# Relation table: both matmul operands extended to 128 partitions, with a cleared upper half

A Trainium2 kernel in raw Bass, reviewed for correctness before it was run.

## The reference

~~~python
import numpy as np
import jax
import jax.numpy as jnp
def _softmax(x, axis=-1):
    return jax.nn.softmax(x, axis=axis)
def _gelu(x):
    return jax.nn.gelu(x, approximate=True)
def _silu(x):
    return jax.nn.silu(x)
def _sigmoid(x):
    return jax.nn.sigmoid(x)
def _layernorm(x, axis=-1, eps=1e-05):
    m = jnp.mean(x, axis=axis, keepdims=True)
    v = jnp.var(x, axis=axis, keepdims=True)
    return (x - m) / jnp.sqrt(v + eps)
def _scatter_add(tgt, idx, src, axis=0):
    return tgt.at[idx].add(src)
def _segment_sum(src, seg, n):
    return jax.ops.segment_sum(src, seg, n)
kernel_name = 'mk_gnn_preln_d4_gnn_r8_b00188'
def setup_inputs(seed: int=0):
    np.random.seed(seed)
    _w = jnp.asarray
    def _rec_inputs():
        import jax
        import jax.numpy as jnp
        _gk = jax.random.key(seed)
        x = -0.0005121 + 1.001 * jax.random.normal(jax.random.fold_in(_gk, 1), (6250, 64), jnp.float32)
        src = jax.random.randint(jax.random.fold_in(_gk, 2), (200000,), 0, 6250, jnp.int32)
        dst = jnp.minimum((6250 * jax.random.uniform(jax.random.fold_in(_gk, 3), (200000,)) ** 2.0).astype(jnp.int32), 49999)
        _o = jnp.argsort(dst, stable=True)
        src = src[_o]
        dst = dst[_o]
        edge_attr_64 = -5.3897e-05 + 0.999841 * jax.random.normal(jax.random.fold_in(_gk, 13), (200000, 64), jnp.float32)
        edge_type_24 = jax.random.randint(jax.random.fold_in(_gk, 15), (200000,), 0, 24, jnp.int32)
        return (x, src, dst, edge_attr_64, edge_type_24)
    x, src, dst, edge_attr_64, edge_type_24 = _rec_inputs()
    def _L0_gnn_setup():
        import jax, jax.numpy as jnp
        import numpy as np
        N_NODES = 6250
        N_EDGES = 50000
        DIM = 64
        HEADS = 4
        BN_EPS = 1e-05
        def glorot(key, shape, fan_in, fan_out):
            std = np.sqrt(6.0 / (fan_in + fan_out))
            return jax.random.uniform(key, shape, jnp.float32, -std, std)
        def segment_softmax(a, seg, num_segments):
            m = jax.ops.segment_max(a, seg, num_segments=num_segments)
            e = jnp.exp(a - m[seg])
            s = jax.ops.segment_sum(e, seg, num_segments=num_segments)
            return e / (s[seg] + 1e-16)
        key = jax.random.key(seed)
        ks = jax.random.split(key, 6)
        x = jax.random.normal(ks[0], (N_NODES, DIM), jnp.float32)
        edge_attr = jax.random.normal(ks[1], (N_EDGES, DIM), jnp.float32)
        edge_index = jax.random.randint(ks[2], (2, N_EDGES), 0, N_NODES, jnp.int64)
        W = glorot(ks[3], (2 * DIM, HEADS * DIM), 2 * DIM, HEADS * DIM)
        att = glorot(ks[4], (1, HEADS, 2 * DIM), 2 * DIM, 1)
        bias = jnp.zeros((DIM,), jnp.float32)
        bn_gamma = jnp.ones((HEADS,), jnp.float32)
        bn_beta = jnp.zeros((HEADS,), jnp.float32)
        return {'x': x, 'edge_attr': edge_attr, 'W': W, 'att': att, 'bias': bias, 'bn_gamma': bn_gamma, 'bn_beta': bn_beta, 'edge_index': edge_index}
    _L0_gnn_all = _L0_gnn_setup()
    _L0_gnn_in = {k: v for k, v in _L0_gnn_all.items() if k in ('W', 'att', 'bias', 'bn_gamma', 'bn_beta')}
    del _L0_gnn_all
    def _L1_gnn_setup():
        import jax, jax.numpy as jnp
        import numpy as np
        N_NODES = 12500
        key = jax.random.key(seed)
        k1, k2 = jax.random.split(key)
        x = jax.random.normal(k1, (N_NODES, 64), dtype=jnp.float32)
        edge_index = jax.random.randint(k2, (2, 200000), 0, N_NODES, dtype=jnp.int64)
        return {'x': x, 'edge_index': edge_index}
    _L1_gnn_all = _L1_gnn_setup()
    _L1_gnn_in = {k: v for k, v in _L1_gnn_all.items() if k in ()}
    del _L1_gnn_all
    def _L2_gnn_setup():
        import jax, jax.numpy as jnp
        import numpy as np
        N_NODES = 12500
        N_EDGES = 150000
        HDIM = 64
        NUM_RELS = 24
        def _rel_graph_conv(h, src, dst, rel, W):
            n = h.shape[0]
            hw = jnp.einsum('nd,rdh->nrh', h, W)
            msgs = hw[src, rel]
            agg = jax.ops.segment_sum(msgs, dst, num_segments=n)
            deg = jax.ops.segment_sum(jnp.ones((src.shape[0],), h.dtype), dst, num_segments=n)
            agg = agg / jnp.maximum(deg, 1.0)[:, None]
            return jax.nn.relu(agg)
        key = jax.random.key(seed)
        k1, k2, k3, k4, k5, k6 = jax.random.split(key, 6)
        scale = 1.0 / np.sqrt(HDIM)
        return {'h': jax.random.normal(k1, (N_NODES, HDIM), dtype=jnp.float32), 'src': jax.random.randint(k2, (N_EDGES,), 0, N_NODES, dtype=jnp.int64) if jax.config.jax_enable_x64 else jax.random.randint(k2, (N_EDGES,), 0, N_NODES, dtype=jnp.int32), 'dst': jax.random.randint(k3, (N_EDGES,), 0, N_NODES, dtype=jnp.int32), 'rel': jax.random.randint(k4, (N_EDGES,), 0, NUM_RELS, dtype=jnp.int32), 'W1': jax.random.normal(k5, (NUM_RELS, HDIM, HDIM), dtype=jnp.float32) * scale, 'W2': jax.random.normal(k6, (NUM_RELS, HDIM, HDIM), dtype=jnp.float32) * scale}
    _L2_gnn_all = _L2_gnn_setup()
    _L2_gnn_in = {k: v for k, v in _L2_gnn_all.items() if k in ('W1', 'W2')}
    del _L2_gnn_all
    def _L3_gnn_setup():
        import jax, jax.numpy as jnp
        import numpy as np
        N = 8192
        E = 131072
        DIN = 64
        DOUT = 64
        def _linear(x, W, b):
            return x @ W.T + b
        def _mean_agg(h, norm, src, dst, n_nodes):
            msg = (h * norm)[src]
            summed = jax.ops.segment_sum(msg, dst, num_segments=n_nodes)
            deg = jax.ops.segment_sum(jnp.ones((dst.shape[0],), h.dtype), dst, num_segments=n_nodes)
            return summed / jnp.maximum(deg, 1.0)[:, None]
        key = jax.random.key(seed)
        ks = jax.random.split(key, 16)
        inp = {'feat': jax.random.normal(ks[0], (N, DIN), dtype=jnp.float32), 'norm': jax.random.uniform(ks[1], (N, 1), dtype=jnp.float32), 'src': jax.random.randint(ks[2], (E,), 0, N, dtype=jnp.int32), 'dst': jax.random.randint(ks[3], (E,), 0, N, dtype=jnp.int32)}
        s = 0.05
        inp['W_self'] = jax.random.normal(ks[4], (DOUT, DIN)) * s
        inp['b_self'] = jnp.zeros((DOUT,), jnp.float32)
        inp['W_self_high'] = jax.random.normal(ks[5], (DOUT, DIN)) * s
        inp['b_self_high'] = jnp.zeros((DOUT,), jnp.float32)
        inp['W_neigh'] = jax.random.normal(ks[6], (DOUT, DIN)) * s
        inp['b_neigh'] = jnp.zeros((DOUT,), jnp.float32)
        inp['W_neigh_high'] = jax.random.normal(ks[7], (DOUT, DIN)) * s
        inp['b_neigh_high'] = jnp.zeros((DOUT,), jnp.float32)
        inp['W_id'] = jax.random.normal(ks[8], (DOUT, DIN)) * s
        inp['b_id'] = jnp.zeros((DOUT,), jnp.float32)
        inp['w_att_low'] = jax.random.normal(ks[9], (1, DOUT)) * s
        inp['w_att_high'] = jax.random.normal(ks[10], (1, DOUT)) * s
        inp['w_att_mlp'] = jax.random.normal(ks[11], (1, DOUT)) * s
        inp['W_att'] = jax.random.normal(ks[12], (3, 3)) * s
        return inp
    _L3_gnn_all = _L3_gnn_setup()
    _L3_gnn_in = {k: v for k, v in _L3_gnn_all.items() if k in ('W_self', 'b_self', 'W_self_high', 'b_self_high', 'W_neigh', 'b_neigh', 'W_neigh_high', 'b_neigh_high', 'W_id', 'b_id', 'w_att_low', 'w_att_high', 'w_att_mlp', 'W_att')}
    del _L3_gnn_all
    return {'x': x, 'src': src, 'dst': dst, 'edge_attr_64': edge_attr_64, 'edge_type_24': edge_type_24, 'L0_gnn_W': _L0_gnn_in['W'], 'L0_gnn_att': _L0_gnn_in['att'], 'L0_gnn_bias': _L0_gnn_in['bias'], 'L0_gnn_bn_gamma': _L0_gnn_in['bn_gamma'], 'L0_gnn_bn_beta': _L0_gnn_in['bn_beta'], 'L2_gnn_W1': _L2_gnn_in['W1'], 'L2_gnn_W2': _L2_gnn_in['W2'], 'L3_gnn_W_self': _L3_gnn_in['W_self'], 'L3_gnn_b_self': _L3_gnn_in['b_self'], 'L3_gnn_W_self_high': _L3_gnn_in['W_self_high'], 'L3_gnn_b_self_high': _L3_gnn_in['b_self_high'], 'L3_gnn_W_neigh': _L3_gnn_in['W_neigh'], 'L3_gnn_b_neigh': _L3_gnn_in['b_neigh'], 'L3_gnn_W_neigh_high': _L3_gnn_in['W_neigh_high'], 'L3_gnn_b_neigh_high': _L3_gnn_in['b_neigh_high'], 'L3_gnn_W_id': _L3_gnn_in['W_id'], 'L3_gnn_b_id': _L3_gnn_in['b_id'], 'L3_gnn_w_att_low': _L3_gnn_in['w_att_low'], 'L3_gnn_w_att_high': _L3_gnn_in['w_att_high'], 'L3_gnn_w_att_mlp': _L3_gnn_in['w_att_mlp'], 'L3_gnn_W_att': _L3_gnn_in['W_att']}
def reference(x, src, dst, edge_attr_64, edge_type_24, L0_gnn_W, L0_gnn_att, L0_gnn_bias, L0_gnn_bn_gamma, L0_gnn_bn_beta, L2_gnn_W1, L2_gnn_W2, L3_gnn_W_self, L3_gnn_b_self, L3_gnn_W_self_high, L3_gnn_b_self_high, L3_gnn_W_neigh, L3_gnn_b_neigh, L3_gnn_W_neigh_high, L3_gnn_b_neigh_high, L3_gnn_W_id, L3_gnn_b_id, L3_gnn_w_att_low, L3_gnn_w_att_high, L3_gnn_w_att_mlp, L3_gnn_W_att):
    import jax
    import jax.numpy as jnp
    def _L0_gnn_ref(x, edge_attr, W, att, bias, bn_gamma, bn_beta, edge_index):
        import jax, jax.numpy as jnp
        import numpy as np
        N_NODES = 6250
        N_EDGES = 50000
        DIM = 64
        HEADS = 4
        BN_EPS = 1e-05
        def glorot(key, shape, fan_in, fan_out):
            std = np.sqrt(6.0 / (fan_in + fan_out))
            return jax.random.uniform(key, shape, jnp.float32, -std, std)
        def segment_softmax(a, seg, num_segments):
            m = jax.ops.segment_max(a, seg, num_segments=num_segments)
            e = jnp.exp(a - m[seg])
            s = jax.ops.segment_sum(e, seg, num_segments=num_segments)
            return e / (s[seg] + 1e-16)
        act = jax.nn.softplus
        i, j = (edge_index[0], edge_index[1])
        x_i = x[i]
        x_j = x[j]
        out_i = act(jnp.concatenate([x_i, edge_attr], -1) @ W).reshape(-1, HEADS, DIM)
        out_j = act(jnp.concatenate([x_j, edge_attr], -1) @ W).reshape(-1, HEADS, DIM)
        alpha = act((jnp.concatenate([out_i, out_j], -1) * att).sum(-1))
        mu = alpha.mean(0)
        var = alpha.var(0)
        alpha = (alpha - mu) * jax.lax.rsqrt(var + BN_EPS) * bn_gamma + bn_beta
        alpha = act(alpha)
        alpha = segment_softmax(alpha, i, N_NODES)
        msg = out_j * alpha[:, :, None]
        aggr = jax.ops.segment_sum(msg, i, num_segments=N_NODES)
        out = aggr.mean(1) + bias
        return out
    def _L1_gnn_ref(x, edge_index):
        import jax, jax.numpy as jnp
        import numpy as np
        N_NODES = 12500
        src, dst = (edge_index[0], edge_index[1])
        msgs = x[src]
        out = jax.ops.segment_sum(msgs, dst, num_segments=x.shape[0])
        return out
    def _L2_gnn_ref(h, src, dst, rel, W1, W2):
        import jax, jax.numpy as jnp
        import numpy as np
        N_NODES = 12500
        N_EDGES = 150000
        HDIM = 64
        NUM_RELS = 24
        def _rel_graph_conv(h, src, dst, rel, W):
            n = h.shape[0]
            hw = jnp.einsum('nd,rdh->nrh', h, W)
            msgs = hw[src, rel]
            agg = jax.ops.segment_sum(msgs, dst, num_segments=n)
            deg = jax.ops.segment_sum(jnp.ones((src.shape[0],), h.dtype), dst, num_segments=n)
            agg = agg / jnp.maximum(deg, 1.0)[:, None]
            return jax.nn.relu(agg)
        h = _rel_graph_conv(h, src, dst, rel, W1)
        h = _rel_graph_conv(h, src, dst, rel, W2)
        return h
    def _L3_gnn_ref(feat, norm, src, dst, W_self, b_self, W_self_high, b_self_high, W_neigh, b_neigh, W_neigh_high, b_neigh_high, W_id, b_id, w_att_low, w_att_high, w_att_mlp, W_att):
        import jax, jax.numpy as jnp
        import numpy as np
        N = 8192
        E = 131072
        DIN = 64
        DOUT = 64
        def _linear(x, W, b):
            return x @ W.T + b
        def _mean_agg(h, norm, src, dst, n_nodes):
            msg = (h * norm)[src]
            summed = jax.ops.segment_sum(msg, dst, num_segments=n_nodes)
            deg = jax.ops.segment_sum(jnp.ones((dst.shape[0],), h.dtype), dst, num_segments=n_nodes)
            return summed / jnp.maximum(deg, 1.0)[:, None]
        n = feat.shape[0]
        self_low = jax.nn.relu(_linear(feat, W_self, b_self))
        self_high = jax.nn.relu(_linear(feat, W_self_high, b_self_high))
        neigh_low = _mean_agg(jax.nn.relu(_linear(feat, W_neigh, b_neigh)), norm, src, dst, n)
        neigh_high = _mean_agg(jax.nn.relu(_linear(feat, W_neigh_high, b_neigh_high)), norm, src, dst, n)
        low = self_low + neigh_low
        high = self_high - neigh_high
        identity = jax.nn.relu(_linear(feat, W_id, b_id))
        logits = jnp.concatenate([low @ w_att_low.T, high @ w_att_high.T, identity @ w_att_mlp.T], axis=1)
        att = jax.nn.softmax(jax.nn.sigmoid(logits) @ W_att.T / 3.0, axis=1)
        rst = 3.0 * (att[:, 0:1] * low + att[:, 1:2] * high + att[:, 2:3] * identity)
        return rst
    edge_index = jnp.stack([src, dst])
    deg = jnp.maximum(jax.ops.segment_sum(jnp.ones(dst.shape, jnp.float32), dst, num_segments=6250), 1.0)
    deg_isqrt = deg ** (-0.5)
    h = jnp.maximum(_layernorm(x, axis=-1), 0.0)
    x = x + _L0_gnn_ref(h, edge_attr_64, L0_gnn_W, L0_gnn_att, L0_gnn_bias, L0_gnn_bn_gamma, L0_gnn_bn_beta, edge_index)
    h = jnp.maximum(_layernorm(x, axis=-1), 0.0)
    x = x + _L1_gnn_ref(h, edge_index)
    h = jnp.maximum(_layernorm(x, axis=-1), 0.0)
    x = x + _L2_gnn_ref(h, src, dst, edge_type_24, L2_gnn_W1, L2_gnn_W2)
    h = jnp.maximum(_layernorm(x, axis=-1), 0.0)
    x = x + _L3_gnn_ref(h, deg_isqrt[:, None], src, dst, L3_gnn_W_self, L3_gnn_b_self, L3_gnn_W_self_high, L3_gnn_b_self_high, L3_gnn_W_neigh, L3_gnn_b_neigh, L3_gnn_W_neigh_high, L3_gnn_b_neigh_high, L3_gnn_W_id, L3_gnn_b_id, L3_gnn_w_att_low, L3_gnn_w_att_high, L3_gnn_w_att_mlp, L3_gnn_W_att)
    return x
_drawn_inputs = setup_inputs
def setup_inputs(seed=0):
    import zlib
    import numpy as np
    out = dict(_drawn_inputs(seed))
    spreads = {'L0_gnn_bias': (0.0, 0.1),
     'L0_gnn_bn_gamma': (1.0, 0.6),
     'L0_gnn_bn_beta': (0.0, 2.0),
     'L3_gnn_b_self': (0.0, 2.0),
     'L3_gnn_b_self_high': (0.0, 2.0),
     'L3_gnn_b_neigh': (0.0, 2.0),
     'L3_gnn_b_neigh_high': (0.0, 2.0),
     'L3_gnn_b_id': (0.0, 2.0)}
    factors = {'edge_attr_64': 6.956,
     'L2_gnn_W1': 8.0,
     'L2_gnn_W2': 8.0,
     'L3_gnn_W_self': 7.73,
     'L3_gnn_W_self_high': 8.0,
     'L3_gnn_W_neigh': 55.611,
     'L3_gnn_W_neigh_high': 51.729,
     'L3_gnn_W_id': 7.682,
     'L3_gnn_w_att_low': 64.0,
     'L3_gnn_w_att_high': 64.0,
     'L3_gnn_w_att_mlp': 64.0,
     'L3_gnn_W_att': 64.0}
    for name, (base, spread) in spreads.items():
        noise = np.random.default_rng([zlib.crc32(name.encode()), seed]).standard_normal(out[name].shape)
        drawn = base * np.exp(spread * noise) if base else spread * noise
        out[name] = jnp.asarray(drawn.astype(out[name].dtype))
    for name, factor in factors.items():
        out[name] = (out[name] * factor).astype(out[name].dtype)
    return out
~~~

## The kernel before

This version passed the check below.

Parts that the change does not touch are left out, as marked.

~~~python
from contextlib import ExitStack
import numpy as np
import concourse.bass as bass
from concourse import mybir
from concourse.alu_op_type import AluOpType as ALU
F32, BF16, I32, U32 = mybir.dt.float32, mybir.dt.bfloat16, mybir.dt.int32, mybir.dt.uint32
ACT = mybir.ActivationFunctionType
AX = mybir.AxisListType
N, E, D, HEADS, RELS = 6250, 200000, 64, 4, 24
P = 128
NB = 50
NBU = 49
G = 8
T = -(-E // (2 * G * P)) * 2 * G
EP = T * P
PAD_NODE = NBU * P - 1
W = -(-(T + NBU - 1) // (2 * G)) * 2 * G
SPAN = 4
GS = G // SPAN
WS = -(-(T // SPAN + NBU - 1) // (4 * GS)) * 4 * GS
WK = -(-(W + G) // P)
WKS = -(-(WS + 2 * GS) // P)
TC = 112
KC = T // TC
TA = T + 2 * G
NPAD = NB * P
OUTJ, ROW = HEADS * D, 264
SHIFT = 13
LD = 1 << SHIFT
NU = NBU * P
LIST = 32
LISTS = T // LIST
LISTS_SOFTMAX, LISTS_ATTENTION = 9, 30
EPS = 1e-5
TWO = range(2)
assert KC * TC == T and TC <= P and NU <= LD and LISTS * LIST == T
class Mem:
# ... lines 38 to 44 left out
    def sb(self, name, shape, dt=F32):
        return self.ctx.enter_context(self.nc.sbuf_tensor(f"{self.tag}_{name}", shape, dt, side=self.side))
    def ps(self, name, shape, dt=F32):
        return self.ctx.enter_context(self.nc.psum_tensor(f"{self.tag}_{name}", shape, dt))
class Own:
    def __init__(self, nc, name):
        self.sem, self.n = nc.alloc_semaphore(name), 0
# ... lines 52 to 89 left out
class Net:
# ... lines 91 to 94 left out
    def sem(self, name, keep=False):
        self.made += 1
        made = self.nc.alloc_semaphore(f"{name}_{self.made}")
# ... lines 98 to 194 left out
def index_lists(net, m, e):
# ... lines 196 to 202 left out
    with Mem(nc, "il") as t:
# ... lines 204 to 213 left out
        with nc.Block() as block:
# ... lines 215 to 224 left out
            def _(pe):
                for i, (n, k0, some) in enumerate(chunks):
                    if k0 == 0:
                        pe.wait_ge(rows_made, n + 1)
                    if i >= 2:
                        pe.wait_ge(copied, i - 1)
                    for k in range(some):
                        ins = pe.transpose(tp[i % 2][:, k, 0:TC], flt[n][:, k0 + k, :], net.ident[0:TC, 0:TC])
                    ins.then_inc(turned, 1)
            @block.vector
            def _(v):
# ... lines 236 to 241 left out
                v.tensor_copy(flt[1][:, :, :], raw[1][:, :, :]).then_inc(rows_made, 1)
                for i, (n, k0, some) in enumerate(chunks):
                    u = (net.src_u, net.dst_u)[n]
                    v.wait_ge(turned, i + 1)
                    v.tensor_copy(u[:, k0 * TC:(k0 + some) * TC].rearrange("p (k c) -> p k c", k=some),
                                  tp[i % 2][:, 0:some, 0:TC]).then_inc(copied, 1)
                v.memset(net.src_u[:, T:TA], 0)
                done(v.memset(net.dst_u[:, T:TA], 0))
# ... lines 250 to 270 left out
def histogram_src(net, m):
# ... lines 272 to 274 left out
    GH = 16
# ... lines 276 to 376 left out
class Rows:
    def __init__(self, net, m, tag, wk, dt, broadcast):
        self.tag, self.wide, self.broadcast = tag, wk * P, broadcast
        self.flat = net.nc.dram_tensor(f"{tag}_flat", [self.wide], dt).ap()
# ... lines 381 to 414 left out
def edge_pass(net, e):
    nc, a = net.nc, net.a
    GP = G * P
    K2 = G // 2
    GROUPS = T // (2 * G)
# ... lines 420 to 448 left out
    ZERO = NU * LD // (P * 2 * GROUPS)
    zero = e.sb("zero", [P, ZERO])
    count_parts = net.count_d[0:NU * LD].rearrange("(n p c) -> n p c", p=P, c=ZERO)
    zero_made, cleared = net.sem("edge_zero_made"), net.sem("edge_cleared")
    sem = lambda name, keep=False: net.sem("edge_" + name, keep)
    weights_loaded, spare_made = sem("weights_loaded"), sem("spare_made")
    ea_loaded, ids_loaded = [sem(f"ea_loaded{q}") for q in TWO], [sem(f"ids_loaded{q}") for q in TWO]
    ea_free, ids_free = sem("ea_free"), sem("ids_free")
# ... lines 457 to 465 left out
    with nc.Block() as block:
        @block.sync
        def _(sp):
            sp.dma_start(w_i[:, :], a["W"]).then_inc(weights_loaded, 16)
            sp.dma_start(w_j[0:D, :], a["W"][D:2 * D, :]).then_inc(weights_loaded, 16)
            sp.dma_start(w_j[D:2 * D, :], a["W"][0:D, :]).then_inc(weights_loaded, 16)
            for half in TWO:
                sp.dma_start(att[:, half * OUTJ:(half + 1) * OUTJ].rearrange("p (h d) -> p h d", h=HEADS),
                             a["att"][:, half * D:(half + 1) * D].partition_broadcast(P)
                             ).then_inc(weights_loaded, 16)
            sp.sem_inc(ea_free, 2)
            sp.sem_inc(ids_free, 2)
# ... lines 478 to 489 left out
            with Loop(nc, sp, GROUPS) as it:
                for q in TWO:
                    load_group((it * 2 + q + 1) * G, 1 - q)
                    sp.dma_start(count_parts[bass.ds(it * 2 + q, 1), :, :].rearrange("n p c -> (n p) c"),
                                 zero[:, :]).then_inc(cleared, 16)
            sp.wait_ge(cleared, 16 * 2 * GROUPS)
        @block.gpsimd
        def _(pool):
# ... lines 498 to 528 left out
        def _(s):
            def ids(c0, q):
                s.copy(idx_s[q][:, :], net.src_u[:, bass.ds(c0, G)])
                s.copy(idx_d[q][:, :], net.dst_u[:, bass.ds(c0, G)]).then_inc(idx_ready, 1)
            def turn(q):
                for half in TWO:
                    s.wait_ge(turned, 1).then_inc(turned, -1)
                    cols = bass.ds(half * 4 * P, 4 * P)
                    s.copy(in_i[q][0:D, cols], tp[0:D, :, :].rearrange("p j e -> p (j e)"))
                    s.copy(in_j[q][D:2 * D, cols], tp[D:2 * D, :, :].rearrange("p j e -> p (j e)")
                           ).then_inc(in_ready, 1)
            def save(j):
                s.wait_ge(moved, 1).then_inc(moved, -1)
                s.copy(upto[j % 2][:, :], nxt[:, :]).then_inc(saved, 1)
            ids(0, 0)
            ids(G, 1)
# ... lines 545 to 563 left out
        def _(pe):
# ... lines 565 to 592 left out
            pe.sem_inc(at_free, 2)
            pe.wait_ge(weights_loaded, 80)
            turn(0, 32 * G)
            out_of(0, 0)
# ... lines 597 to 613 left out
        def _(v):
# ... lines 615 to 630 left out
            v.wait_ge(first_ids, 1)
            v.wait_ge(weights_loaded, 80)
            with Loop(nc, v, GROUPS) as it:
                for q in TWO:
# ... lines 635 to 675 left out
def edge_softmax(net, m):
# ... lines 677 to 681 left out
    with Mem(nc, "sm") as t:
# ... lines 683 to 729 left out
        with nc.Block() as block:
# ... lines 731 to 764 left out
            def _(pe):
# ... lines 766 to 769 left out
                for values in (src_i, dst_i, rel_i):
                    for k0, some in chunks:
                        n += 1
                        pe.wait_ge(turnable, n)
                        for k in range(some):
                            ins = pe.transpose(tp[:, k, :], values[:, k0 + k, :], net.ident[:, :])
                        ins.then_inc(turned, 1)
# ... lines 777 to 799 left out
            def _(v):
# ... lines 801 to 808 left out
                for what, values, out in (("src", src_i, net.gsrc), ("dst", dst_i, net.dloc), ("rel", rel_i, net.grel)):
# ... lines 810 to 814 left out
                    elif what == "rel":
                        done(v.scalar_tensor_tensor(rel_i, src_i, float(RELS), rel_i, ALU.mult, ALU.add))
                    v.sem_inc(turnable, 1)
                    for i, (k0, some) in enumerate(chunks):
                        n += 1
                        v.wait_ge(turned, n)
                        done(v.tensor_copy(out[:, k0 * P:(k0 + some) * P],
                                           tp[:, 0:some, :].rearrange("p k e -> p (k e)")))
                        if i + 1 < len(chunks):
                            v.sem_inc(turnable, 1)
# ... lines 825 to 960 left out
def attention_sum(net, acc):
    nc = net.nc
    GROUPS = WS // (4 * GS)
    row_items = net.rows_d.rearrange("(n p t) r -> n p t r", t=SPAN, p=P)
    weight_items = net.weight_d.rearrange("(n p t) h -> n p t h", t=SPAN, p=P)
    with Mem(nc, "at") as t:
# ... lines 967 to 982 left out
        with nc.Block() as block:
            @block.scalar
            def _(s):
                def list_tiles(w0, r):
                    s.wait_ge(til_free, 1).then_inc(til_free, -1)
                    s.copy(til[r][:, :], net.row_tsrc[:, bass.ds(w0, GS)]).then_inc(til_listed, 1)
                def one_hots(q):
                    s.wait_ge(placed, 1).then_inc(placed, -1)
# ... lines 991 to 1000 left out
                with Loop(nc, s, GROUPS) as it:
                    for r in range(4):
                        w0 = (it * 4 + r) * GS
                        list_tiles(w0 + 2 * GS, (r + 2) % 4)
                        s.wait_ge(blk_free, 1).then_inc(blk_free, -1)
                        s.copy(blk[r % 2][:, :], net.row_bsrc[:, bass.ds(w0, GS)]).then_inc(blk_listed, 1)
                        one_hots(1 - r % 2)
            @block.sync
# ... lines 1009 to 1080 left out
def dense_sum(net, tag, source, wide, target, add):
    nc = net.nc
    RING = 3
    halves = ((0, 25), (25, NBU))
    most = 25 * P
    with Mem(nc, tag) as t:
# ... lines 1087 to 1089 left out
        tp = t.ps("tp", [P, 512])
        some = 512 // wide
        count_rows = net.count_d[0:NU * LD].rearrange("(b p c) -> b p c", p=P, c=LD)
        sem = lambda name: net.sem_again("dense_" + name)
        loaded = [sem(f"loaded{r}") for r in range(RING)]
        cnt_free, summed, moved, turned, taken = (sem(x) for x in ("cnt_free", "summed", "moved", "turned", "taken"))
        with nc.Block() as block:
            @block.sync
            def _(sp):
                sp.sem_inc(cnt_free, RING)
                n = 0
                for b0, b1 in halves:
                    for b in range(NBU):
                        sp.wait_ge(cnt_free, 1).then_inc(cnt_free, -1)
                        sp.dma_start(cnt[n % RING][:, 0:(b1 - b0) * P], count_rows[b, :, b0 * P:b1 * P]
                                     ).then_inc(loaded[n % RING], 16)
                        n += 1
                sp.wait_ge(cnt_free, RING).then_inc(cnt_free, -RING)
            @block.tensor
            def _(pe):
                n = 0
                for b0, b1 in halves:
                    cols = (b1 - b0) * P
                    for b in range(NBU):
                        pe.wait_ge(loaded[n % RING], 16).then_inc(loaded[n % RING], -16)
# ... lines 1115 to 1123 left out
                    pe.sem_inc(cnt_free, 1)
                    for i, k0 in enumerate(range(0, b1 - b0, some)):
                        if i:
                            pe.wait_ge(taken, 1).then_inc(taken, -1)
                        for k in range(k0, min(k0 + some, b1 - b0)):
                            ins = pe.transpose(tp[:, (k - k0) * wide:(k - k0 + 1) * wide],
                                               turn[:, k * P:(k + 1) * P], net.ident[0:wide, 0:wide])
# ... lines 1131 to 1133 left out
            def _(v):
                for b0, b1 in halves:
                    cols = (b1 - b0) * P
                    v.wait_ge(summed, 1).then_inc(summed, -1)
                    v.tensor_copy(turn[:, 0:cols], ps[:, 0:cols]).then_inc(moved, 1)
                    for k0 in range(0, b1 - b0, some):
                        k1 = min(k0 + some, b1 - b0)
                        v.wait_ge(turned, 1).then_inc(turned, -1)
                        here = target[:, b0 + k0:b0 + k1, 0:wide]
                        got = tp[:, 0:(k1 - k0) * wide].rearrange("p (k w) -> p k w", w=wide)
                        if add:
# ... lines 1145 to 1147 left out
def gather_sum(net, tag, table, index, acc, cols, ones=False):
    nc = net.nc
    RING = 4
    GROUPS = W // G
    TRIPS, REST = GROUPS // RING, GROUPS % RING
    LIST = RING * G
# ... lines 1154 to 1166 left out
        got_free, onehot, summed, ps_free, added, ones_made = (
            sem(x) for x in ("got_free", "onehot", "summed", "ps_free", "added", "ones_made"))
        with nc.Block() as block:
            @block.sync
            def _(sp):
                def lists(w0, i):
                    sp.wait_ge(idx_free, 1).then_inc(idx_free, -1)
                    sp.dma_start(idx[i][:, :], index[:, bass.ds(w0, LIST)]).then_inc(idx_ready[i], 16)
                    sp.wait_ge(blk_free, 1).then_inc(blk_free, -1)
                    sp.dma_start(blk[i][:, :], net.row_dst[:, bass.ds(w0, LIST)]).then_inc(blk_ready[i], 16)
                sp.sem_inc(idx_free, 2)
                sp.sem_inc(blk_free, 2)
                with Loop(nc, sp, TRIPS // 2) as it:
                    for i in TWO:
                        lists((it * 2 + i) * LIST, i)
                lists(TRIPS * LIST, 0)
                sp.wait_ge(idx_free, 2).then_inc(idx_free, -2)
                sp.wait_ge(blk_free, 2).then_inc(blk_free, -2)
            @block.gpsimd
            def _(pool):
                def fetch(r, i):
                    pool.wait_ge(got_free, 1).then_inc(got_free, -1)
                    for j in range(G):
                        k = r * G + j
                        pool.indirect_dma_start(
                            out=got[r][:, j, 0:cols], out_offset=None, in_=table,
                            in_offset=bass.IndirectOffsetOnAxis(ap=idx[i][:, k:k + 1], axis=0)
                        ).then_inc(gathered[r], 16)
                pool.sem_inc(got_free, RING)
                with Loop(nc, pool, TRIPS // 2):
                    for i in TWO:
                        pool.wait_ge(idx_ready[i], 16).then_inc(idx_ready[i], -16)
                        for r in range(RING):
                            fetch(r, i)
                pool.wait_ge(idx_ready[0], 16).then_inc(idx_ready[0], -16)
                for r in range(REST):
                    fetch(r, 0)
                pool.wait_ge(got_free, RING).then_inc(got_free, -RING)
            @block.tensor
            def _(pe):
                def sums(r, landed, list_done):
                    q = r % 2
                    pe.wait_ge(onehot, 1).then_inc(onehot, -1)
                    pe.wait_ge(gathered[r], landed)
                    if list_done:
                        pe.sem_inc(idx_free, 1)
                    pe.wait_ge(ps_free, 1).then_inc(ps_free, -1)
                    for j in range(G):
                        ins = pe.matmul(ps[q][:, j, 0:wide], oh[q][:, j, :], got[r][:, j, 0:wide], start=True,
                                        stop=True)
                    ins.then_inc(summed, 1)
                pe.sem_inc(ps_free, 2)
                pe.wait_ge(ones_made, 1).then_inc(ones_made, -1)
                with Loop(nc, pe, TRIPS) as it:
                    for r in range(RING):
                        sums(r, it * (16 * G) + (16 * G + before[r]), r == RING - 1)
                for r in range(REST):
                    sums(r, 16 * G * (TRIPS + 1) + before[r], r == REST - 1)
                pe.wait_ge(ps_free, 2).then_inc(ps_free, -2)
            @block.vector
            def _(v):
                def one_hots(w0, q):
                    v.tensor_tensor(oh[q][:, :, :], net.iota[:, None, :].to_broadcast([P, G, P]),
                                    net.dloc[:, bass.ds(w0, G)].unsqueeze(2).to_broadcast([P, G, P]),
                                    ALU.is_equal).then_inc(onehot, 1)
                def add(r, i):
                    q = r % 2
                    v.wait_ge(summed, 1).then_inc(summed, -1)
                    v.sem_inc(got_free, 1)
                    add_items(net, v, acc, blk[i][:, r * G:(r + 1) * G], added, lambda j: ps[q][:, j, 0:wide], wide)
                    v.sem_inc(ps_free, 1)
                done = net.v_done.of(v)
                if ones:
                    for r in range(RING):
                        v.memset(got[r][:, :, cols:wide], 1.0)
                done(v.memset(acc[:, :], 0.0))
                v.sem_inc(ones_made, 1)
                one_hots(0, 0)
                with Loop(nc, v, TRIPS // 2) as it:
                    for i in TWO:
                        v.wait_ge(blk_ready[i], 16).then_inc(blk_ready[i], -16)
                        for r in range(RING):
                            w0 = (it * 2 + i) * LIST + r * G
                            one_hots(w0 + G, 1 - r % 2)
                            add(r, i)
                        v.sem_inc(blk_free, 1)
                v.wait_ge(blk_ready[0], 16).then_inc(blk_ready[0], -16)
                for r in range(REST):
                    if r + 1 < REST:
                        one_hots((TRIPS * RING + r + 1) * G, 1 - r % 2)
                    add(r, 0)
                v.sem_inc(blk_free, 1)
def after_attention(net, acc, bias, norm):
    nc, a, x = net.nc, net.a, net.x
    loaded = net.sem_again("x_loaded")
    with nc.Block() as block:
        @block.sync
        def _(sp):
            sp.dma_start(x[:, :, :], node_view(a["x"])).then_inc(loaded, 16)
            sp.dma_start(bias[:, :], a["bias"].partition_broadcast(P)).then_inc(loaded, 16)
        @block.gpsimd
        def _(pool):
            scatter_counts(net, pool, LISTS - LISTS_SOFTMAX - LISTS_ATTENTION)
        @block.vector
        def _(v):
            done = net.v_done.of(v)
            v.wait_ge(loaded, 32).then_inc(loaded, -32)
            done(v.scalar_tensor_tensor(x[:, :, :], by_block(acc)[:, :, 0:D], 1.0 / HEADS, x[:, :, :],
                                        ALU.mult, ALU.add))
            done(v.tensor_tensor(x[:, :, :], x[:, :, :], bias[:, None, :].to_broadcast([P, NB, D]), ALU.add))
            norm.vector(v, x, done)
        @block.scalar
        def _(s):
            norm.scalar(s)
def norm_of_x(net, norm):
    with net.nc.Block() as block:
        @block.vector
        def _(v):
            norm.vector(v, net.x, net.v_done.of(v))
        @block.scalar
        def _(s):
            norm.scalar(s)
def degrees(net, acc):
    nc = net.nc
    deg_made, root_made = net.sem("l2_deg_made"), net.sem("l2_root_made")
    with nc.Block() as block:
        @block.vector
        def _(v):
            done = net.v_done.of(v)
            v.tensor_scalar(net.norm[:, :], by_block(acc)[:, :, D], 1.0, None, ALU.max).then_inc(deg_made, 1)
            v.wait_ge(deg_made, 1)
            done(v.reciprocal(net.rdeg[:, :], net.norm[:, :]))
            v.wait_ge(root_made, 1)
            done(v.reciprocal(net.isqrt[:, :], net.root[:, :]))
        @block.scalar
        def _(s):
            s.wait_ge(deg_made, 1)
            s.activation(net.root[:, :], net.norm[:, :], ACT.Sqrt).then_inc(root_made, 1)
def relation_table(net, tag, h, w, table):
    nc = net.nc
    wide = RELS * D
    part = wide // 3
    RING = 4
    lots = [(b0, min(4, NB - b0)) for b0 in range(0, NB, 4)]
    with Mem(nc, tag) as t:
        ws = t.sb("ws", [D, RELS, D])
        ht = t.sb("ht", [D, NB * P])
        out = [t.sb(f"out{r}", [P, wide]) for r in range(RING)]
        tp = [t.ps(f"tp{q}", [D, 4, P]) for q in TWO]
        ps = [t.ps(f"ps{q}", [P, wide]) for q in TWO]
        blocks = table.rearrange("(b p) f -> p b f", p=P)
        sem = lambda name: net.sem_again("table_" + name)
        weights_loaded = sem("weights_loaded")
        turned = [sem(f"turned{q}") for q in TWO]
        tp_free = [sem(f"tp_free{q}") for q in TWO]
        done, done_too, ps_free_s, ps_free_v = (sem(x) for x in ("done", "done_too", "ps_free_s", "ps_free_v"))
        emptied_s, emptied_v = sem("emptied_s"), sem("emptied_v")
        out_free, out_free_too = sem("out_free"), sem("out_free_too")
        stored = [sem(f"stored{r}") for r in range(RING)]
        with nc.Block() as block:
            @block.sync
            def _(sp):
                with nc.allow_non_contiguous_dma("weights by relation, once"):
                    sp.dma_start(ws[:, :, :], w.rearrange("r d f -> d r f")).then_inc(weights_loaded, 16)
                sp.sem_inc(out_free, RING)
                sp.sem_inc(out_free_too, RING)
                sp.sem_inc(ps_free_s, 2)
                sp.sem_inc(ps_free_v, 2)
                for q in TWO:
                    sp.sem_inc(tp_free[q], 1)
                for b in range(NB):
                    sp.wait_ge(emptied_s, 1).then_inc(emptied_s, -1)
                    sp.wait_ge(emptied_v, 1).then_inc(emptied_v, -1)
                    sp.sem_inc(ps_free_s, 1)
                    sp.sem_inc(ps_free_v, 1)
                    sp.dma_start(blocks[:, b:b + 1, :], out[b % RING][:, :].unsqueeze(1)).then_inc(stored[b % RING], 16)
                    if b >= 2:
                        sp.wait_ge(stored[(b - 2) % RING], 16).then_inc(stored[(b - 2) % RING], -16)
                        sp.sem_inc(out_free, 1)
                        sp.sem_inc(out_free_too, 1)
                for b in (NB - 2, NB - 1):
                    sp.wait_ge(stored[b % RING], 16).then_inc(stored[b % RING], -16)
                sp.wait_ge(out_free, RING - 2).then_inc(out_free, 2 - RING)
                sp.wait_ge(out_free_too, RING - 2).then_inc(out_free_too, 2 - RING)
                sp.wait_ge(ps_free_s, 2).then_inc(ps_free_s, -2)
                sp.wait_ge(ps_free_v, 2).then_inc(ps_free_v, -2)
            @block.tensor
            def _(pe):
                for i, (b0, some) in enumerate(lots):
                    pe.wait_ge(tp_free[i % 2], 1).then_inc(tp_free[i % 2], -1)
                    for k in range(some):
                        ins = pe.transpose(tp[i % 2][:, k, :], h[:, b0 + k, :], net.ident[:, :])
                    ins.then_inc(turned[i % 2], 1)
                pe.wait_ge(weights_loaded, 16).then_inc(weights_loaded, -16)
                for q in TWO:
                    pe.wait_ge(tp_free[q], 1).then_inc(tp_free[q], -1)
                for b in range(NB):
                    pe.wait_ge(ps_free_s, 1).then_inc(ps_free_s, -1)
                    pe.wait_ge(ps_free_v, 1).then_inc(ps_free_v, -1)
                    for c in range(3):
                        ins = pe.matmul(ps[b % 2][:, c * 512:(c + 1) * 512], ht[:, b * P:(b + 1) * P],
                                        ws[:, 8 * c:8 * c + 8, :].rearrange("d r f -> d (r f)"), start=True, stop=True)
                    ins.then_inc(done, 1)
            @block.vector
            def _(v):
                for i, (b0, some) in enumerate(lots):
                    if i % 2 == 0:
                        v.wait_ge(turned[0], 1).then_inc(turned[0], -1)
                        v.tensor_copy(ht[:, b0 * P:(b0 + some) * P],
                                      tp[0][:, 0:some, :].rearrange("d k e -> d (k e)")).then_inc(tp_free[0], 1)
                for b in range(NB):
                    v.wait_ge(done_too, 1).then_inc(done_too, -1)
                    v.wait_ge(out_free_too, 1).then_inc(out_free_too, -1)
                    v.tensor_copy(out[b % RING][:, 2 * part:wide], ps[b % 2][:, 2 * part:wide]).then_inc(emptied_v, 1)
            @block.scalar
            def _(s):
                for i, (b0, some) in enumerate(lots):
                    if i % 2:
                        s.wait_ge(turned[1], 1).then_inc(turned[1], -1)
                        s.copy(ht[:, b0 * P:(b0 + some) * P],
                               tp[1][:, 0:some, :].rearrange("d k e -> d (k e)")).then_inc(tp_free[1], 1)
                for b in range(NB):
                    s.wait_ge(done, 1).then_inc(done, -1)
                    s.sem_inc(done_too, 1)
                    s.wait_ge(out_free, 1).then_inc(out_free, -1)
                    s.copy(out[b % RING][:, 0:2 * part], ps[b % 2][:, 0:2 * part]).then_inc(emptied_s, 1)
def relation_mean(net, tag, acc, h, last):
    nc, v = net.nc, net.nc.vector
    with nc.Block() as block:
        @block.vector
        def _(v):
            done = net.v_done.of(v)
            done(v.tensor_tensor(h[:, 0:NB, :], by_block(acc)[:, :, 0:D],
                                 net.rdeg[:, :].unsqueeze(2).to_broadcast([P, NB, D]), ALU.mult))
            done(v.tensor_scalar(h[:, 0:NB, :], h[:, 0:NB, :], 0.0, None, ALU.max))
            if last:
                done(v.tensor_tensor(net.x[:, :, :], net.x[:, :, :], h[:, 0:NB, :], ALU.add))
def channel_tables(net, h, own, table):
    nc, a = net.nc, net.a
    with Mem(nc, "ch") as t:
        ws = t.sb("ws", [D + 1, 5 * D])
        hs = [t.sb(f"hs{q}", [P, D + 1]) for q in TWO]
        nb = [t.sb(f"nb{q}", [P, 1]) for q in TWO]
        ht = [t.sb(f"ht{q}", [D + 1, P]) for q in TWO]
        tp = t.ps("tp", [D + 1, P])
        ps = [t.ps(f"ps{q}", [P, 5 * D]) for q in TWO]
        sem = lambda name: net.sem(f"ch_{name}")
        weights_loaded, taken, turned, copied, done, kept, scaled, normed = (
            sem(x) for x in ("weights_loaded", "taken", "turned", "copied", "done", "kept", "scaled", "normed"))
        with nc.Block() as block:
            @block.sync
            def _(sp):
                for i, name in enumerate(("self", "self_high", "id", "neigh", "neigh_high")):
                    sp.dma_start(ws[0:D, i * D:(i + 1) * D], a["Wt_" + name]).then_inc(weights_loaded, 16)
                    sp.dma_start(ws[D:D + 1, i * D:(i + 1) * D],
                                 a["b_" + name].rearrange("(a d) -> a d", a=1)).then_inc(weights_loaded, 16)
            @block.tensor
            def _(pe):
                def turn(q):
                    pe.wait_ge(taken, 1).then_inc(taken, -1)
                    pe.transpose(tp[:, :], hs[q][:, :], net.ident[:, :]).then_inc(turned, 1)
                pe.sem_inc(scaled, 2)
                pe.wait_ge(weights_loaded, 160)
                turn(0)
                with Loop(nc, pe, NB // 2):
                    for q in TWO:
                        pe.wait_ge(copied, 1).then_inc(copied, -1)
                        turn(1 - q)
                        pe.wait_ge(scaled, 1).then_inc(scaled, -1)
                        pe.matmul(ps[q][:, :], ht[q][:, :], ws[:, :], start=True, stop=True).then_inc(done, 1)
            @block.vector
            def _(v):
                def take(b, q):
                    v.tensor_copy(hs[q][:, 0:D], h[:, bass.ds(b, 1), :].rearrange("p b d -> p (b d)")
                                  ).then_inc(taken, 1)
                def copy_turned(q):
                    v.wait_ge(turned, 1).then_inc(turned, -1)
                    v.tensor_copy(ht[q][:, :], tp[:, :]).then_inc(copied, 1)
                own_done = net.v_done.of(v)
                for q in TWO:
                    own_done(v.memset(hs[q][:, D:D + 1], 1.0))
                take(0, 0)
                copy_turned(0)
                with Loop(nc, v, NB // 2) as it:
                    for q in TWO:
                        b = it * 2 + q
                        take(b + 1, 1 - q)
                        v.tensor_copy(nb[q][:, :], net.isqrt[:, bass.ds(b, 1)]).then_inc(normed, 1)
                        copy_turned(1 - q)
                        v.wait_ge(normed, 1).then_inc(normed, -1)
                        v.wait_ge(kept, 1).then_inc(kept, -1)
                        v.tensor_scalar(table[:, bass.ds(b, 1), :].rearrange("p b f -> p (b f)"),
                                        ps[q][:, 3 * D:5 * D], 0.0, nb[q][:, 0:1], ALU.max,
                                        ALU.mult).then_inc(scaled, 1)
            @block.scalar
            def _(s):
                with Loop(nc, s, NB // 2) as it:
                    for q in TWO:
                        b = it * 2 + q
                        s.wait_ge(done, 1).then_inc(done, -1)
                        s.activation(own[:, bass.ds(b, 1), :].rearrange("p b f -> p (b f)"),
                                     ps[q][:, 0:3 * D], ACT.Relu).then_inc(kept, 1)
def channel_mix(net, acc, own):
    nc, a = net.nc, net.a
    with Mem(nc, "mix") as t:
        wa = t.sb("wa", [P, 3, D])
        w3 = t.sb("w3", [P, 3, 3])
        tmp = t.sb("tmp", [P, NB, D])
        lg = t.sb("lg", [P, NB, 3])
        at = t.sb("at", [P, NB, 3])
        pr = t.sb("pr", [P, NB, 3])
        mx = t.sb("mx", [P, NB])
        logits, squashed, shifted, raised = (
            net.sem(f"mix_{x}") for x in ("logits", "squashed", "shifted", "raised"))
        loaded, mixed, stored = net.sem_again("x_loaded"), net.sem_again("x_ready"), net.sem_again("x_stored")
        by_node = lambda x, n: x[:, :].unsqueeze(2).to_broadcast([P, NB, n])
        with nc.Block() as block:
            @block.sync
            def _(sp):
                for i, name in enumerate(("low", "high", "mlp")):
                    sp.dma_start(wa[:, i, :], a["att_" + name].partition_broadcast(P)).then_inc(loaded, 16)
                sp.dma_start(w3[:, :, :], a["W_att"].partition_broadcast(P)).then_inc(loaded, 16)
                sp.wait_ge(mixed, 1)
                sp.dma_start(node_view(net.out), net.x[:, :, :]).then_inc(stored, 16)
                sp.wait_ge(stored, 16)
            @block.scalar
            def _(s):
                s.wait_ge(logits, 1)
                s.activation(lg[:, :, :], lg[:, :, :], ACT.Sigmoid).then_inc(squashed, 1)
                s.wait_ge(shifted, 1)
                s.activation(at[:, :, :], at[:, :, :], ACT.Exp).then_inc(raised, 1)
            @block.vector
            def _(v):
                done = net.v_done.of(v)
                v.wait_ge(loaded, 64)
                for i, op in ((0, ALU.add), (1, ALU.subtract)):
                    o = own[:, :, i * D:(i + 1) * D]
                    done(v.tensor_tensor(tmp[:, :, :], by_block(acc)[:, :, i * D:(i + 1) * D],
                                         by_node(net.rdeg, D), ALU.mult))
                    done(v.tensor_tensor(o, o, tmp[:, :, :], op))
                for i in range(3):
                    done(v.tensor_tensor(tmp[:, :, :], own[:, :, i * D:(i + 1) * D],
                                         wa[:, i:i + 1, :].to_broadcast([P, NB, D]), ALU.mult))
                    done(v.tensor_reduce(lg[:, :, i], tmp[:, :, :], AX.X, ALU.add))
                v.sem_inc(logits, 1)
                v.wait_ge(squashed, 1)
                for j in range(3):
                    done(v.tensor_tensor(pr[:, :, :], lg[:, :, :], w3[:, j:j + 1, :].to_broadcast([P, NB, 3]),
                                         ALU.mult))
                    done(v.tensor_reduce(at[:, :, j], pr[:, :, :], AX.X, ALU.add))
                done(v.tensor_scalar(at[:, :, :], at[:, :, :], 1.0 / 3.0, None, ALU.mult))
                done(v.tensor_reduce(mx[:, :], at[:, :, :], AX.X, ALU.max))
                v.tensor_tensor(at[:, :, :], at[:, :, :], by_node(mx, 3), ALU.subtract).then_inc(shifted, 1)
                v.wait_ge(raised, 1)
                done(v.tensor_reduce(mx[:, :], at[:, :, :], AX.X, ALU.add))
                done(v.reciprocal(mx[:, :], mx[:, :]))
                done(v.tensor_scalar(mx[:, :], mx[:, :], 3.0, None, ALU.mult))
                done(v.tensor_tensor(at[:, :, :], at[:, :, :], by_node(mx, 3), ALU.mult))
                for i in range(3):
                    done(v.tensor_tensor(tmp[:, :, :], own[:, :, i * D:(i + 1) * D],
                                         at[:, :, i:i + 1].to_broadcast([P, NB, D]), ALU.mult))
                    done(v.tensor_tensor(net.x[:, :, :], net.x[:, :, :], tmp[:, :, :], ALU.add))
                v.sem_inc(mixed, 1)
def build(nc, a, out):
    net = Net(nc, a)
    net.out = out
    dram = lambda name, shape: nc.dram_tensor(name, shape, F32).ap()
# ... lines 1534 to 1537 left out
    net.weight_d = dram("weight_d", [EP, HEADS])
    rel_d = [dram(f"rel{i}_d", [NPAD, RELS * D]) for i in range(2)]
    net.spare_d = dram("spare_d", [2, P, 1])
    with nc.allow_non_contiguous_dma("columns of the edge rows, once"), Mem(nc, "all", "right") as m:
# ... lines 1542 to 1588 left out
def kernel(**inputs):
# ... lines 1590 to 1605 left out
    args = {k: nc.dram_tensor(f"in_{k}", v.shape, mybir.dt.from_np(v.dtype), kind="ExternalInput").ap()
            for k, v in arrays.items()}
    out = nc.dram_tensor("out", (NPAD, D), F32, kind="ExternalOutput").ap()
# ... lines 1609 to 1612 left out
~~~

## The change

`relation_table` multiplies the transposed node features by the 24 relation matrices, a product that contracts over only 64 partitions. The change gives `ws` and `ht` all 128 partitions, so each matmul runs on every row of the array. The data stay in partitions 0 to 63. VectorE zeroes partitions 64 to 127 once per call and signals TensorE through a new semaphore `cleared`, so the added rows contribute nothing to the sums.

~~~diff
--- before.py
+++ after.py
@@ -1308,16 +1308,16 @@
     part = wide // 3
     RING = 4
     lots = [(b0, min(4, NB - b0)) for b0 in range(0, NB, 4)]
     with Mem(nc, tag) as t:
-        ws = t.sb("ws", [D, RELS, D])
-        ht = t.sb("ht", [D, NB * P])
+        ws = t.sb("ws", [P, RELS, D])
+        ht = t.sb("ht", [P, NB * P])
         out = [t.sb(f"out{r}", [P, wide]) for r in range(RING)]
         tp = [t.ps(f"tp{q}", [D, 4, P]) for q in TWO]
         ps = [t.ps(f"ps{q}", [P, wide]) for q in TWO]
         blocks = table.rearrange("(b p) f -> p b f", p=P)
         sem = lambda name: net.sem_again("table_" + name)
-        weights_loaded = sem("weights_loaded")
+        weights_loaded, cleared = sem("weights_loaded"), sem("cleared")
         turned = [sem(f"turned{q}") for q in TWO]
         tp_free = [sem(f"tp_free{q}") for q in TWO]
         done, done_too, ps_free_s, ps_free_v = (sem(x) for x in ("done", "done_too", "ps_free_s", "ps_free_v"))
         emptied_s, emptied_v = sem("emptied_s"), sem("emptied_v")
@@ -1326,9 +1326,9 @@
         with nc.Block() as block:
             @block.sync
             def _(sp):
                 with nc.allow_non_contiguous_dma("weights by relation, once"):
-                    sp.dma_start(ws[:, :, :], w.rearrange("r d f -> d r f")).then_inc(weights_loaded, 16)
+                    sp.dma_start(ws[0:D, :, :], w.rearrange("r d f -> d r f")).then_inc(weights_loaded, 16)
                 sp.sem_inc(out_free, RING)
                 sp.sem_inc(out_free_too, RING)
                 sp.sem_inc(ps_free_s, 2)
                 sp.sem_inc(ps_free_v, 2)
@@ -1357,8 +1357,9 @@
                     for k in range(some):
                         ins = pe.transpose(tp[i % 2][:, k, :], h[:, b0 + k, :], net.ident[:, :])
                     ins.then_inc(turned[i % 2], 1)
                 pe.wait_ge(weights_loaded, 16).then_inc(weights_loaded, -16)
+                pe.wait_ge(cleared, 2).then_inc(cleared, -2)
                 for q in TWO:
                     pe.wait_ge(tp_free[q], 1).then_inc(tp_free[q], -1)
                 for b in range(NB):
                     pe.wait_ge(ps_free_s, 1).then_inc(ps_free_s, -1)
@@ -1368,12 +1369,14 @@
                                         ws[:, 8 * c:8 * c + 8, :].rearrange("d r f -> d (r f)"), start=True, stop=True)
                     ins.then_inc(done, 1)
             @block.vector
             def _(v):
+                v.memset(ws[D:P, :, :], 0.0).then_inc(cleared, 1)
+                v.memset(ht[D:P, :], 0.0).then_inc(cleared, 1)
                 for i, (b0, some) in enumerate(lots):
                     if i % 2 == 0:
                         v.wait_ge(turned[0], 1).then_inc(turned[0], -1)
-                        v.tensor_copy(ht[:, b0 * P:(b0 + some) * P],
+                        v.tensor_copy(ht[0:D, b0 * P:(b0 + some) * P],
                                       tp[0][:, 0:some, :].rearrange("d k e -> d (k e)")).then_inc(tp_free[0], 1)
                 for b in range(NB):
                     v.wait_ge(done_too, 1).then_inc(done_too, -1)
                     v.wait_ge(out_free_too, 1).then_inc(out_free_too, -1)
@@ -1382,9 +1385,9 @@
             def _(s):
                 for i, (b0, some) in enumerate(lots):
                     if i % 2:
                         s.wait_ge(turned[1], 1).then_inc(turned[1], -1)
-                        s.copy(ht[:, b0 * P:(b0 + some) * P],
+                        s.copy(ht[0:D, b0 * P:(b0 + some) * P],
                                tp[1][:, 0:some, :].rearrange("d k e -> d (k e)")).then_inc(tp_free[1], 1)
                 for b in range(NB):
                     s.wait_ge(done, 1).then_inc(done, -1)
                     s.sem_inc(done_too, 1)
~~~

## The check

The check is the build for the chip, then a run in the instruction-level simulator with its race detector on. The run must end, and the outputs must be finite and agree with the reference within bounds. The ways it can end:

A. it passes
B. a data race: two accesses to the same memory (SBUF, PSUM or DRAM) that nothing orders, a PSUM bank conflict among them
C. a semaphore race: a wait that different increments can meet, or an increment or clear that is not ordered with a wait and can change what the wait sees
D. deadlock or hang: instructions wait on each other for ever, whether the build finds the cycle, the simulator stops, or the run times out
E. NaN or inf turns up in an output or on the way
F. wrong values: finite, but they differ from the reference by more than the check allows
G. a read of memory that was never written or still holds another tile's data, or an access out of bounds
H. the build refuses the kernel: no space, an operand or instruction that the hardware rules do not allow, or a check of the builder such as low-precision accumulation
I. the chip stops the program with an error

## The review, before the run

**Uninitialised reads.** This is the main risk, because the matmul still takes `ht[:, b * P:(b + 1) * P]` and `ws[:, 8 * c:8 * c + 8, :]`, which now mean 128 rows.
- The upper rows are fully covered by `v.memset(ws[D:P, :, :], 0.0)` (1536 columns) and `v.memset(ht[D:P, :], 0.0)` (6400 columns).
- The lower rows of `ws` come from one DMA into `ws[0:D, :, :]`, whose shape [64, 24, 64] matches `r d f -> d r f`.
- The lower rows of `ht` come from 13 lots, twelve of four blocks and one of two. That is 50 blocks, or 6400 columns.
- Both copies were changed to `ht[0:D, ...]`, the VectorE one and the ScalarE one. Both therefore still match the 64 partitions of `tp`.
- No NaN can meet a zero row, since both operands are zero there.

**Order of memsets and matmuls.** Each memset carries `.then_inc(cleared, 1)`. TensorE executes `pe.wait_ge(cleared, 2).then_inc(cleared, -2)` before its first matmul. Only two increments exist per call, so a value of 2 means both writes have finished. The wait stands outside the loop over `b`, and nothing writes the upper rows again.

**Order of copies and matmuls.** This is unchanged.
- `tp_free[0]` receives 1 + 7 increments against 7 + 1 waits.
- `tp_free[1]` receives 1 + 6 increments against 6 + 1 waits.
- The last wait on each comes after every copy of that parity.

**Writers of one tile running together.** The `ws` DMA runs beside the `ws` memset, and ScalarE's first copy may run beside the `ht` memset. Nothing orders the `ws` DMA with its memset or ScalarE's first copy with the `ht` memset, but the partitions are disjoint: 0–63 against 64–127. `channel_tables` in the version that passed already writes `ws[0:D, ...]` and `ws[D:D + 1, ...]` in the same columns by unordered DMAs, so the detector separates partitions.

**The semaphore over two calls.** `cleared` comes from `net.sem_again`, like its neighbours, and must end at zero. It goes 0, 1, 2, 0. The second call's memsets lie in a later `nc.Block()`, as do the increments of every other `table_` semaphore. The prefix `table_` keeps it apart from `edge_cleared`.

**Deadlock.** The memsets are the first VectorE instructions and wait for nothing. TensorE reaches the new wait after issuing its transposes, and those need only SyncE's starting increments of `tp_free` and the VectorE and ScalarE copies. VectorE reaches its first copy later by about (1536 + 6400) / 0.96 ns, roughly 8 µs. That is a delay only.

**Space.** The allocator reserves a tile's bytes on all 128 partitions even when the tile has fewer. `ws` at 6 KiB and `ht` at 25 KiB per partition therefore cost what they did before. PSUM is untouched: `tp` takes one bank twice and `ps` three banks twice, which makes eight.

**Reuse of the upper rows.** Partitions 64–127 at these addresses may have belonged to an earlier stage. The four `out` tiles in the same pool already covered all 128 partitions. The visible stages drain their DMAs before they end. Here, every `stored[...]` is waited for, including the last two blocks.

**Hardware rules.** A memset that starts at partition 64 and covers 64 partitions is aligned to a quadrant. The matmul is [128, 128] by [128, 512] in fp32, with each output exactly one bank. The operands agree on 128 contraction rows.

**Numerics.** The added products are 0 × 0, so every sum keeps its value.

**Least trust.** The definition of `sem_again` and the total of allocated semaphores are not shown. One more semaphore could exceed the budget if it were exactly full. Nothing visible suggests that, and `sem_again` exists to share semaphores.

Chances: A 93%, B 2%, C 1%, D 0.5%, E 0.5%, F 0.5%, G 0.5%, H 1.5%, I 0.5%.

Forecast: A

## The result

The version passed the check. It also gave the right result on a Trainium2 chip.

## Which parts matter

Each of these was run through the same check:

- the change without its part at lines 1330 to 1330 (from `sp.dma_start(ws[:, :, :], w.rearrange("r d f -> d r f")).then_inc(weig`) of the kernel before: was refused by the build ("AssertionError: in_.size() = 98304, out.size() = 196608 in_.shape = (64, 24, 64), out.shape = (128, 24, 64) /   line 1612, in kernel: build(nc, args, out) /   line 1574, in build: relation_table(net, f"l2t{i}", norm.blocks, a[f"W{i + 1}"], rel_d[i])")
- the change without its part at lines 1372 to 1372 (from `for i, (b0, some) in enumerate(lots):`) of the kernel before: deadlocked ("DeadlockException: Deadlock detected! / simulate(): machine quiescent with 5 timeline(s) still parked — deadlock: /   core 0 I-4623: parked on SemWait { wait: SyncWait { sync_type: semaphore, id: 157, ant_name: Some("table_emptied_s_126"), wait_mode: sem_ge_imm, wait_value: Some(1), wait_reg: None }, receive_overhead_ns: 0 }")

## Why

**Cleared rows before the matmuls.** Each matmul reads 128 partitions of `ht` and `ws`. The upper 64 are written only by `v.memset(ws[D:P, :, :], 0.0)` and `v.memset(ht[D:P, :], 0.0)`. Each memset raises `cleared` by 1 on completion. TensorE runs `pe.wait_ge(cleared, 2).then_inc(cleared, -2)` once, before its loop over `b`. Nothing else in the code shown raises `cleared`, so 2 means both writes have finished. The value returns to 0 for the next call.

**The run without the memsets.** Here the wait stays and nothing raises `cleared`.
- In TensorE's code, the wait on `cleared` stands before the matmul loop, whose last matmul per block raises `done`.
- In ScalarE's code, the wait on `done` stands before the copy that raises `emptied_s`. VectorE waits for `done_too`, which ScalarE raises after `done`.
- In SyncE's code, the wait on `emptied_s` opens each trip of the store loop.

So TensorE waits for an increment that no instruction makes. ScalarE waits for TensorE, VectorE for ScalarE, and SyncE for ScalarE. The printed line shows the end of the chain, a wait on `table_emptied_s_126` for 1. The print names one of the five parked timelines; the TensorE wait follows from the code. This is a missing increment rather than a cycle. It shows that the matmuls are held back by these memsets.

**Lower rows and shapes.** Once `ws` has 128 partitions, every use that meant 64 has to say so. The run without the DMA's edit was refused: 64 · 24 · 64 = 98304 elements against 128 · 24 · 64 = 196608. The two copies into `ht` were narrowed to `ht[0:D, ...]` in the same way, to match the 64 partitions of `tp`. Leaving either of those wide is not run.

**Coverage of `ht`.** There are 13 lots: twelve of four blocks and one of two. They fill 50 · 128 = 6400 columns of partitions 0–63, and the memset fills the same columns of partitions 64–127. TensorE's last wait on each `tp_free[q]` follows every copy of that parity. With the starting increments, the counts are 1 + 7 raised against 7 + 1 waited for, and 1 + 6 against 6 + 1.

**Unordered neighbours.** The `ws` DMA runs beside the `ws` memset. ScalarE's first copy into `ht`, of lot 1, depends on TensorE's transposes, not on the `ht` memset. Neither pair is ordered. ScalarE's later copies come behind the memset, because TensorE's lot 2 waits on `tp_free[0]` for VectorE's first copy, which VectorE issues after the memsets. Each pair touches partitions 0–63 on one side and 64–127 on the other, and the run ended clean with the race detector on.

**Numerics.** Both operands are zero in the added rows, so each added product is 0 × 0. Clearing only one of the two would leave the matmul reading upper rows of the other that nothing in this call had written; not run.

**Not settled.** No run removes the `cleared` wait while keeping the memsets, so what the detector would report there is not run. No timing is shown, so whether the wider contraction gains anything is not measured; the Trainium skill's page "TensorE: Matmul & The Clock Gate" gives a single K=32 matmul the same time as a K=128 one, which speaks against a gain.

## On a chip

The version also gave the right result on a Trainium2 chip, so correctness there rests on that run as well as the simulator. What remains open is speed: no timing is shown for the extra memsets or for the 128-row matmuls.

## The review in hindsight

The forecast was right. The deciding step was matching two increments of `cleared` against one wait for 2 placed before every matmul, together with checking that memsets and copies cover all 128 partitions of both operands. The run without the memsets agrees with that count, and the refused build agrees with the shape check on the `ws` DMA.

One argument was weaker than it was put. From two DMAs in `channel_tables` the review concluded "so the detector separates partitions". Those DMAs are issued by the same engine, so they do not show how the detector treats two different engines. The pairs here are a DMA beside a VectorE memset, and ScalarE's first copy beside a VectorE memset. The sounder ground was the plain fact it also gave: partitions 0–63 and 64–127 share no bytes. The clean run now covers these pairs.

The doubt about the total of allocated semaphores was fair, since `sem_again` is left out above, and the passing build closes it.

## What to carry to other kernels

When a tile is widened, visit every use that took the whole partition range: loads and copies whose other side kept its size must be narrowed, and reads that now span the new rows need a writer that they wait for. The build refused the one load that was left wide.

When a new wait is added, name the instructions that raise it and count them against the waited value. With those instructions gone, the printed deadlock line named a semaphore further down the chain, so trace back from it to the wait that nothing satisfies.
